# Attention phase rescheduled: second layer norm moved one step earlier, first-step projections issued ahead of the scores, GPSIMD and Sync queues reordered

A Trainium2 kernel in raw Bass for eight cores, reviewed for correctness before it was run.

## The reference

~~~python
import numpy as np
import jax
import jax.numpy as jnp
def _softmax(x, axis=-1):
    return jax.nn.softmax(x, axis=axis)
def _gelu(x):
    return jax.nn.gelu(x, approximate=True)
def _silu(x):
    return jax.nn.silu(x)
def _sigmoid(x):
    return jax.nn.sigmoid(x)
def _layernorm(x, axis=-1, eps=1e-5):
    m = jnp.mean(x, axis=axis, keepdims=True)
    v = jnp.var(x, axis=axis, keepdims=True)
    return (x - m) / jnp.sqrt(v + eps)
def _scatter_add(tgt, idx, src, axis=0):
    return tgt.at[idx].add(src)
def _segment_sum(src, seg, n):
    return jax.ops.segment_sum(src, seg, n)
kernel_name = 'mk_macaron_d1_jaxref_1024_ea94dc'
def setup_inputs(seed: int = 0):
    np.random.seed(seed)
    _w = jnp.asarray
    def _L0_attn_setup():
        import jax, jax.numpy as jnp
        import numpy as np
        HIDDEN = 1024
        HEADS = 16
        HEAD_DIM = HIDDEN // HEADS
        LOCAL = (128, 128)
        ROPE_MAX_POS = LOCAL[0] + LOCAL[1]
        ROPE_BASE = 10000.0
        def make_rope_cache(max_len, dim, base):
            positions = jnp.arange(max_len, dtype=jnp.float32)
            theta = 1.0 / base ** (jnp.arange(0, dim, 2, dtype=jnp.float32) / dim)
            angles = jnp.einsum('i,j->ij', positions, theta)
            return jnp.stack([jnp.cos(angles), jnp.sin(angles)], axis=-1)
        def apply_rope(x, cache):
            S = x.shape[1]
            pos = jnp.arange(S) % cache.shape[0]
            rc = cache[pos][None, :, None, :, :]
            xr = x.reshape(*x.shape[:-1], -1, 2)
            x0, x1 = (xr[..., 0], xr[..., 1])
            c, s = (rc[..., 0], rc[..., 1])
            out = jnp.stack([x0 * c - x1 * s, x1 * c + x0 * s], axis=-1)
            return out.reshape(x.shape)
        def sliding_window_mask(S, window, dtype):
            rel = jnp.arange(S)[:, None] - jnp.arange(S)[None, :]
            inside = (rel >= -window[0]) & (rel <= window[1])
            return jnp.where(inside, jnp.zeros((), dtype), -jnp.inf)[None, None]
        key = jax.random.key(seed)
        k1, k2, k3, k4, k5 = jax.random.split(key, 5)
        B, S = (2, 2048)
        hidden_states = jax.random.normal(k1, (B, S, HIDDEN), dtype=jnp.float32)
        Wqkv_kernel = jax.random.normal(k2, (HIDDEN, 3 * HIDDEN), dtype=jnp.float32) / np.sqrt(HIDDEN)
        Wqkv_bias = jnp.zeros((3 * HIDDEN,), dtype=jnp.float32)
        Wo_kernel = jax.random.normal(k3, (HIDDEN, HIDDEN), dtype=jnp.float32) / np.sqrt(HIDDEN)
        Wo_bias = jnp.zeros((HIDDEN,), dtype=jnp.float32)
        rope_cache = make_rope_cache(ROPE_MAX_POS, HEAD_DIM, ROPE_BASE)
        return {'hidden_states': hidden_states, 'Wqkv_kernel': Wqkv_kernel, 'Wqkv_bias': Wqkv_bias, 'Wo_kernel': Wo_kernel, 'Wo_bias': Wo_bias, 'rope_cache': rope_cache}
    _L0_attn_in = _L0_attn_setup()
    def _L0_ffn_setup():
        import jax, jax.numpy as jnp
        import numpy as np
        DIM = 1024
        def _reference_tuple_inner(x, W_r, W_k, W_v, mu_r, mu_k):
            B, T, C = x.shape
            x_prev = jnp.concatenate([jnp.zeros((B, 1, C), x.dtype), x[:, :-1, :]], axis=1)
            xr = mu_r * x + (1.0 - mu_r) * x_prev
            xk = mu_k * x + (1.0 - mu_k) * x_prev
            r = jax.nn.sigmoid(jnp.einsum('btc,dc->btd', xr, W_r))
            k = jnp.einsum('btc,dc->btd', xk, W_k)
            k_act = jnp.square(jax.nn.relu(k))
            out = r * jnp.einsum('btc,dc->btd', k_act, W_v)
            new_state = x[:, -1, :]
            return (out, new_state)
        key = jax.random.key(seed)
        ks = jax.random.split(key, 6)
        B, T, C = (8, 2048, DIM)
        x = jax.random.normal(ks[0], (B, T, C), dtype=jnp.float32)
        s = 1.0 / np.sqrt(C)
        W_r = jax.random.uniform(ks[1], (C, C), jnp.float32, -s, s)
        W_k = jax.random.uniform(ks[2], (C, C), jnp.float32, -s, s)
        W_v = jax.random.uniform(ks[3], (C, C), jnp.float32, -s, s)
        mu_r = jax.random.uniform(ks[4], (C,), jnp.float32)
        mu_k = jax.random.uniform(ks[5], (C,), jnp.float32)
        return {'x': x, 'W_r': W_r, 'W_k': W_k, 'W_v': W_v, 'mu_r': mu_r, 'mu_k': mu_k}
    _L0_ffn_in = _L0_ffn_setup()
    _d = {
        "L0_attn_hidden_states": _L0_attn_in["hidden_states"],
        "L0_attn_Wqkv_kernel": _L0_attn_in["Wqkv_kernel"],
        "L0_attn_Wqkv_bias": _L0_attn_in["Wqkv_bias"],
        "L0_attn_Wo_kernel": _L0_attn_in["Wo_kernel"],
        "L0_attn_Wo_bias": _L0_attn_in["Wo_bias"],
        "L0_attn_rope_cache": _L0_attn_in["rope_cache"],
        "L0_ffn_W_r": _L0_ffn_in["W_r"],
        "L0_ffn_W_k": _L0_ffn_in["W_k"],
        "L0_ffn_W_v": _L0_ffn_in["W_v"],
        "L0_ffn_mu_r": _L0_ffn_in["mu_r"],
        "L0_ffn_mu_k": _L0_ffn_in["mu_k"],
    }
    _x0 = _d["L0_attn_hidden_states"]
    _d["L0_attn_hidden_states"] = jax.random.normal(jax.random.fold_in(jax.random.key(seed), 1), (4, 4096, 1024), dtype=_x0.dtype)
    del _x0
    return _d
def reference(L0_attn_hidden_states, L0_attn_Wqkv_kernel, L0_attn_Wqkv_bias, L0_attn_Wo_kernel, L0_attn_Wo_bias, L0_attn_rope_cache, L0_ffn_W_r, L0_ffn_W_k, L0_ffn_W_v, L0_ffn_mu_r, L0_ffn_mu_k):
    def _L0_attn_ref(hidden_states, Wqkv_kernel, Wqkv_bias, Wo_kernel, Wo_bias, rope_cache):
        import jax, jax.numpy as jnp
        import numpy as np
        HIDDEN = 1024
        HEADS = 16
        HEAD_DIM = HIDDEN // HEADS
        LOCAL = (128, 128)
        ROPE_MAX_POS = LOCAL[0] + LOCAL[1]
        ROPE_BASE = 10000.0
        def make_rope_cache(max_len, dim, base):
            positions = jnp.arange(max_len, dtype=jnp.float32)
            theta = 1.0 / base ** (jnp.arange(0, dim, 2, dtype=jnp.float32) / dim)
            angles = jnp.einsum('i,j->ij', positions, theta)
            return jnp.stack([jnp.cos(angles), jnp.sin(angles)], axis=-1)
        def apply_rope(x, cache):
            S = x.shape[1]
            pos = jnp.arange(S) % cache.shape[0]
            rc = cache[pos][None, :, None, :, :]
            xr = x.reshape(*x.shape[:-1], -1, 2)
            x0, x1 = (xr[..., 0], xr[..., 1])
            c, s = (rc[..., 0], rc[..., 1])
            out = jnp.stack([x0 * c - x1 * s, x1 * c + x0 * s], axis=-1)
            return out.reshape(x.shape)
        def sliding_window_mask(S, window, dtype):
            rel = jnp.arange(S)[:, None] - jnp.arange(S)[None, :]
            inside = (rel >= -window[0]) & (rel <= window[1])
            return jnp.where(inside, jnp.zeros((), dtype), -jnp.inf)[None, None]
        B, S, _ = hidden_states.shape
        qkv = hidden_states @ Wqkv_kernel + Wqkv_bias
        qkv = qkv.reshape(B, S, 3, HEADS, HEAD_DIM)
        q = qkv[:, :, 0]
        k = qkv[:, :, 1]
        v = qkv[:, :, 2]
        q = apply_rope(q, rope_cache)
        k = apply_rope(k, rope_cache)
        q = jnp.transpose(q, (0, 2, 1, 3))
        k = jnp.transpose(k, (0, 2, 1, 3))
        v = jnp.transpose(v, (0, 2, 1, 3))
        scale = jnp.sqrt(jnp.float32(HEAD_DIM))
        scores = jnp.einsum('bhqd,bhkd->bhqk', q, k) / scale
        mask = sliding_window_mask(S, LOCAL, scores.dtype)
        probs = jax.nn.softmax(scores + mask, axis=-1)
        out = jnp.einsum('bhqk,bhkd->bqhd', probs, v).reshape(B, S, HIDDEN)
        out = out @ Wo_kernel + Wo_bias
        return out
    def _L0_ffn_ref(x, W_r, W_k, W_v, mu_r, mu_k):
        import jax, jax.numpy as jnp
        import numpy as np
        DIM = 1024
        def _reference_tuple_inner(x, W_r, W_k, W_v, mu_r, mu_k):
            B, T, C = x.shape
            x_prev = jnp.concatenate([jnp.zeros((B, 1, C), x.dtype), x[:, :-1, :]], axis=1)
            xr = mu_r * x + (1.0 - mu_r) * x_prev
            xk = mu_k * x + (1.0 - mu_k) * x_prev
            r = jax.nn.sigmoid(jnp.einsum('btc,dc->btd', xr, W_r))
            k = jnp.einsum('btc,dc->btd', xk, W_k)
            k_act = jnp.square(jax.nn.relu(k))
            out = r * jnp.einsum('btc,dc->btd', k_act, W_v)
            new_state = x[:, -1, :]
            return (out, new_state)
        return _reference_tuple_inner(x, W_r, W_k, W_v, mu_r, mu_k)[0]
    x = L0_attn_hidden_states
    x = x + 0.5 * _L0_ffn_ref(_layernorm(x, axis=-1), L0_ffn_W_r, L0_ffn_W_k, L0_ffn_W_v, L0_ffn_mu_r, L0_ffn_mu_k)
    x = x + _L0_attn_ref(_layernorm(x, axis=-1), L0_attn_Wqkv_kernel, L0_attn_Wqkv_bias, L0_attn_Wo_kernel, L0_attn_Wo_bias, L0_attn_rope_cache)
    x = x + 0.5 * _L0_ffn_ref(_layernorm(x, axis=-1), L0_ffn_W_r, L0_ffn_W_k, L0_ffn_W_v, L0_ffn_mu_r, L0_ffn_mu_k)
    return x
~~~

## The kernel before

This version passed the check below.

Parts that the change does not touch are left out, as marked.

~~~python
import numpy as np
import ml_dtypes
import concourse.bass as bass
import concourse.mybir as mybir
from concourse.bass_utils import run_bass_kernel_spmd
from contextlib import ExitStack
F32 = mybir.dt.float32
F16 = mybir.dt.float16
BF16 = mybir.dt.bfloat16
AF = mybir.ActivationFunctionType
ALU = mybir.AluOpType
AX = mybir.AxisListType
AP = bass.AP
NH, HD, DM = 16, 64, 1024
NT = 18
FIRST, LAST = 2, 17
GROUPS = {1: [[0, 1], [2, 3, 4, 5], [6, 7, 8, 9], [10, 11, 12, 13], [14, 15, 16, 17]],
          3: [[2, 3], [4, 5, 6, 7], [8, 9, 10, 11], [12, 13, 14, 15], [16, 17]]}
BLOCKS = {1: ["k0", "r0", "k1", "v0", "r1", "v1", "k2", "r2", "v2", "k3", "r3", "v3", "k4", "r4", "v4"],
          3: ["k0", "r0", "v0", "k1", "r1", "v1", "k2", "r2", "v2", "k3", "r3", "v3", "k4", "r4", "v4"]}
PAIRS = {st: [(g, tl[2 * i:2 * i + 2], 256 * i) for g, tl in enumerate(GROUPS[st]) for i in range(len(tl) // 2)]
         for st in GROUPS}
PAIRS_TO = {st: [sum(1 for p in PAIRS[st] if p[0] <= g) for g in range(len(GROUPS[st]))] for st in GROUPS}
def units_of_ffn():
    order, kind_no = {}, {}
    for st in GROUPS:
        n, kn = 0, {"k": 0, "r": 0, "v": 0}
        for b in BLOCKS[st]:
            kind, g = b[0], int(b[1:])
            subs = range(8) if kind == "k" else [(i, js) for i in range(len(GROUPS[st][g])) for js in range(2)]
            for s in subs:
                order[st, kind, g, s] = n
# ... lines 33 to 35 left out
        for kind in "krv":
            kind_no[st, kind, "all"] = kn[kind]
    return order, kind_no
UN, UK = units_of_ffn()
ORDER_KIND = {st: [None] * sum(1 for key in UN if key[0] == st) for st in GROUPS}
for _key, _n in UN.items():
    ORDER_KIND[_key[0]][_n] = (_key[1], UK[_key])
LN_LIST = [(1, t) for t in range(NT)] + [(2, t) for t in range(8)] + [(2, "H")] + [(2, t) for t in range(8, NT)]
LN_LIST += [(3, t) for t in range(FIRST, LAST + 1)]
LN = {key: n for n, key in enumerate(LN_LIST)}
PE_TRANSPOSED = 6
def tp_of(key):
    n = LN[key]
    if n < PE_TRANSPOSED:
        return "tev", n + 1
    if key == (2, "H"):
        return "hw", 16
    before = sum(1 for m in range(PE_TRANSPOSED, n + 1) if m % 2 == n % 2 and LN_LIST[m] != (2, "H"))
    return f"tp{n % 2}", 16 * before
def slot(ph, t):
    return t % 8 if ph == 1 else (t + 2) % 8
def slot_counts(plan):
    count, at = [0] * 8, {}
    for ph, t in plan:
        count[slot(ph, t)] += 16
        at[ph, t] = count[slot(ph, t)]
    return at
BY_POOL = [(2, t) for t in range(NT)] + [(3, t) for t in range(FIRST, FIRST + 8)]
LD = slot_counts([(1, t) for t in range(NT)] + [(3, t) for t in range(FIRST + 8, LAST + 1)])
LD.update(slot_counts(BY_POOL))
STO = slot_counts([(1, t) for t in range(NT)] + [(3, t) for t in range(FIRST, LAST + 1)])
STO.update(slot_counts([(2, t) for t in range(FIRST, LAST + 1)]))
def ld_sem(ph, t):
    return f"{'ldg' if (ph, t) in BY_POOL else 'ld'}{slot(ph, t)}"
def sto_sem(ph, t):
    return f"{'stg' if ph == 2 else 'sto'}{slot(ph, t)}"
STEPS = 22
def units_of_step(t):
    u = []
    if t < NT:
        u += [("k", 0), ("k", 1)]
        if t >= 1:
            u += [("q", 0), ("q", 1)]
        u += [("v", 0), ("v", 1)]
    if t == 4:
        u += [("b", 0), ("b", 1)]
    if 1 <= t - 4 <= LAST:
        while len(u) < 6:
            u.append(None)
        u += [("o", 0), ("o", 1)]
    return u
U2, EA, EO = {}, {}, {}
U2_LIST = []
for _t in range(STEPS):
    for _u in units_of_step(_t):
        if _u is not None:
            key = (_t,) + _u
            U2[key] = len(U2_LIST)
            U2_LIST.append(key)
            if _u[0] in "bo":
                EO[key] = len(EO) + 1
            else:
                EA[key] = len(EA) + 1
def kv_slot(t):
    return 5 if t == 1 else t % 5
def window(i):
    return [0, 1, 2] if i == 1 else [i - 1, i, i + 1 if i < LAST else 1]
def build_nc():
    nc = bass.Bass("TRN2", target_bir_lowering=False, dynamic_dma_scratch_size=4096)
    dt = nc.dram_tensor
    x0_d = dt("x0", [NT * 128, DM], F32, kind="ExternalInput").ap()
    wqkv_d = dt("wqkv", [DM, 3 * DM], F32, kind="ExternalInput").ap()
    wqkvb_d = dt("wqkvb", [1, 3 * DM], F32, kind="ExternalInput").ap()
    bvt_d = dt("bvt", [128, 8], F32, kind="ExternalInput").ap()
    wo_d = dt("wo", [DM, DM], F32, kind="ExternalInput").ap()
    wob_d = dt("wob", [1, DM], F32, kind="ExternalInput").ap()
    wr_d = dt("wr", [DM, DM], F32, kind="ExternalInput").ap()
    wk_d = dt("wk", [DM, DM], F32, kind="ExternalInput").ap()
    wv_d = dt("wv", [DM, DM], F32, kind="ExternalInput").ap()
    mu_d = dt("mu", [128, 16], F32, kind="ExternalInput").ap()
    cs_d = dt("cs", [128, 2, 3, 64], F32, kind="ExternalInput").ap()
    ident_d = dt("identx", [128, 128], F16, kind="ExternalInput").ap()
    gates_d = dt("gates", [128, 3, 256], BF16, kind="ExternalInput").ap()
    bsel_d = dt("bsel", [128, 1], F32, kind="ExternalInput").ap()
    out_d = dt("out", [16 * 128, DM], F32, kind="ExternalOutput").ap()
    xscr = dt("xscr", [NT * 128, DM], F32).ap()
    nscr = dt("nscr", [NT + 1, 256], F32).ap()
    hscr = dt("hscr", [1, DM], F16).ap()
    st = ExitStack()
    sb = lambda n, s, d: st.enter_context(nc.sbuf_tensor(n, s, d))
# ... lines 126 to 129 left out
    def shared(name, others):
        with ExitStack() as s0:
            tiles = [s0.enter_context(nc.sbuf_tensor(*o)) for o in others]
        return [sb(name, [128, 8, DM], F16)] + tiles
    wo_sb, th1 = shared("wo_sb", [("th1", [128, 4, DM], F32)])
    wq_sb, th3 = shared("wq_sb", [("th3", [128, 4, DM], F32)])
    wka_sb, xk30, xr30 = shared("wka_sb", [("xk30", [128, 8, 512], F16), ("xr30", [128, 8, 512], F16)])
    wva_sb, xk31, xr31 = shared("wva_sb", [("xk31", [128, 8, 512], F16), ("xr31", [128, 8, 512], F16)])
    FFN_W = dict(k=wk_sb, r=wr_sb, v=wv_sb)
    ATT_W = dict(q=wq_sb, k=wka_sb, v=wva_sb, o=wo_sb)
    ln_tm = sb("ln_tm", [128, 2, DM], F16)
    ident = sb("ident", [128, 128], F16)
    row0 = sb("row0", [128, 128], F16)
# ... lines 143 to 160 left out
    FFN_TILES = [("lnf", [128, 2, 8, 272], F16), ("d_fm", [128, 8, 256], F16), ("t_sb", [128, 2, 512], F32),
# ... lines 162 to 164 left out
    ATT_TILES = [("ln2fm", [128, 2, 8, 128], F16), ("bqk", [128, 2 * DM], F16), ("k_tm", [128, DM], F16),
# ... lines 166 to 170 left out
    with ExitStack() as s1:
        for n, s, d in FFN_TILES:
            ffn[n] = s1.enter_context(nc.sbuf_tensor(n, s, d))
    with ExitStack() as s2:
        for n, s, d in ATT_TILES:
            att[n] = s2.enter_context(nc.sbuf_tensor(n, s, d))
    pj = st.enter_context(nc.psum_tensor("pj", [128, 2, 512], F32))
    pv = st.enter_context(nc.psum_tensor("pv", [128, 2, 512], F32))
    sc = st.enter_context(nc.psum_tensor("sc", [128, 2, 1024], F32))
# ... lines 180 to 193 left out
    S = {n: st.enter_context(nc.semaphore(n)) for n in names}
# ... lines 195 to 201 left out
    def gpsimd_program(g):
        own = [0]
        def step(inst):
            own[0] += 1
            return inst.then_inc(S["pl"], 1)
        def weights(dst, src, cols, sem, lo=0, n=DM):
            g.dma_start(dst[:, :, lo:lo + n],
                        AP(src.tensor, cols + lo, [[src.shape[1], 128], [128 * src.shape[1], 8], [1, n]])
                        ).then_inc(S[sem], 16)
        def rstd(n):
            s = n % 4
            g.wait_ge(S["stt"], n + 1)
            step(g.tensor_scalar(mv[:, s, 2:3], mv[:, s, 1:2], 1e-5, None, ALU.add))
            g.wait_ge(S["pl"], own[0])
            g.tensor_tensor(mv[:, s, 3:4], mv[:, s, 2:3], consts[:, 0:1], ALU.pow).then_inc(S["rs"], 1)
        def chunk(dst, src, cols, c, sem):
            g.dma_start(dst[:, c, :], AP(src.tensor, c * 128 * src.shape[1] + cols, [[src.shape[1], 128], [1, DM]])
                        ).then_inc(S[sem], 16)
        def load(ph, t):
            src = xscr[t * 128:(t + 1) * 128, :]
            g.dma_start(xtile(ph, t), src).then_inc(S[ld_sem(ph, t)], 16)
# ... lines 223 to 226 left out
        for n in range(2):
            rstd(n)
        weights(wk_sb, wk_d, 0, "wk1", 512, 512)
        for n in range(2, 4):
            rstd(n)
        weights(wr_sb, wr_d, 0, "wr0", 0, 512)
        weights(wr_sb, wr_d, 0, "wr1", 512, 512)
        weights(wv_sb, wv_d, 0, "wv")
        for n in range(4, 6):
            rstd(n)
        done = 0
        for gr in (2, 3, 4):
            for t in GROUPS[1][gr]:
                rstd(LN[1, t])
            g.wait_ge(S["pc_1"], PAIRS_TO[1][gr])
            upto = {2: 8, 3: 16, 4: 24}[gr]
# ... lines 243 to 250 left out
        for t in range(4):
            g.wait_ge(S[sto_sem(1, t + 10)], STO[1, t + 10])
            g.wait_ge(S[sto_sem(1, t)], STO[1, t])
            load(2, t)
        for t in range(2):
            rstd(LN[2, t])
        g.wait_ge(S["mxr_1"], len(PAIRS[1]))
        g.dma_start(att["bqk"][:, :], AP(wqkvb_d.tensor, 0, [[0, 128], [1, 2 * DM]])).then_inc(S["gb"], 16)
        g.wait_ge(S["mk_1"], UK[1, "k", "all"])
        g.wait_ge(S["mr_1"], UK[1, "r", "all"])
        g.wait_ge(S["rd_1"], UK[1, "v", "all"])
        g.dma_start(bo_in, wob_d).then_inc(S["gc"], 16)
        g.dma_start(att["bvt_sb"][:, :], bvt_d).then_inc(S["gc"], 16)
        for t in range(4, 8):
            g.wait_ge(S[sto_sem(1, t + 10)], STO[1, t + 10])
            g.wait_ge(S[sto_sem(1, t)], STO[1, t])
            load(2, t)
        def stabiliser(i):
            a, b, c = window(i)
            g.wait_ge(S["kq"], i + 2)
            step(g.tensor_scalar(cbt[:, 0:1], kq[:, a, 0:1], kq[:, b, 0:1], kq[:, c, 0:1], ALU.max, ALU.max))
            g.wait_ge(S["pl"], own[0])
            step(g.tensor_tensor(cbt[:, 1:2], cbt[:, 0:1], kq[:, i + 1, 1:2], ALU.mult))
            g.wait_ge(S["pl"], own[0])
            step(g.tensor_tensor(cbt[:, 0:1], cbt[:, 1:2], consts[:, 1:2], ALU.pow))
            g.wait_ge(S["pl"], own[0])
            g.tensor_scalar(cb[:, i:i + 1], cbt[:, 0:1], -0.125, None, ALU.mult).then_inc(S["cb"], 1)
        for t in range(STEPS):
            if t >= 1 and t + 1 < NT:
                rstd(LN[2, t + 1])
            if FIRST <= t - 5 <= LAST:
                j = t - 5
                g.wait_ge(S["eo"], EO[t - 1, "o", 1])
                g.dma_start(xscr[j * 128:(j + 1) * 128, :], xtile(2, j)).then_inc(S[sto_sem(2, j)], 16)
            if t < 4:
                for c in (2 * t, 2 * t + 1):
                    chunk(wo_sb, wo_d, 0, c, "wo")
            if t == 4:
                g.wait_ge(S["ap"], LN[2, 0] + 1)
                load(2, 8)
            if t == 18:
                for u in (2, 3):
                    rstd(LN[3, u])
            if t == 19:
                for u in (4, 5):
                    rstd(LN[3, u])
            if 1 <= t - 2 <= LAST:
                stabiliser(t - 2)
            if 10 <= t + 3 < NT:
                g.wait_ge(S[sto_sem(2, t - 5)], STO[2, t - 5])
                load(2, t + 3)
            if t >= 15:
                g.wait_ge(S[sto_sem(2, t - 5)], STO[2, t - 5])
                g.wait_ge(S[sto_sem(2, t - 13)], STO[2, t - 13])
                load(3, t - 13)
            if t == 6:
                rstd(LN[2, "H"])
                g.wait_ge(S["ap"], LN[2, "H"] + 1)
                load(2, 9)
        g.wait_ge(S["eo"], EO[21, "o", 1])
        g.dma_start(xscr[LAST * 128:(LAST + 1) * 128, :], xtile(2, LAST)).then_inc(S[sto_sem(2, LAST)], 16)
        g.wait_ge(S[sto_sem(2, LAST)], STO[2, LAST])
        g.wait_ge(S[sto_sem(2, 9)], STO[2, 9])
        load(3, 9)
        for u in range(6, LAST + 1):
            rstd(LN[3, u])
        for sn in ("wk0", "wk1", "wr0", "wr1", "wv"):
            g.wait_ge(S[sn], 16)
        for sn in ("wq", "wka", "wva", "wo"):
            g.wait_ge(S[sn], 128)
    def sync_program(y):
        def load(ph, t):
            src = x0_d if ph == 1 else xscr
            y.dma_start(xtile(ph, t), src[t * 128:(t + 1) * 128, :]).then_inc(S[ld_sem(ph, t)], 16)
        def ffn_transpose(stg, t):
            p = next(i for i, pr in enumerate(PAIRS[stg]) if t in pr[1])
            o = 16 + 128 * PAIRS[stg][p][1].index(t)
            y.wait_ge(S["ap"], LN[stg, t] + 1)
            if p >= 2:
                y.wait_ge(S[f"mxr_{stg}"], p - 1)
                y.wait_ge(S[f"pc_{stg}"], p)
            y.dma_start(lnf[:, p % 2, :, o:o + 128], ln_tm[:, LN[stg, t] % 2, :], transpose=True
                        ).then_inc(S[tp_of((stg, t))[0]], 16)
        def ffn_store(stg, t):
            g = next(i for i, tl in enumerate(GROUPS[stg]) if t in tl)
            y.wait_ge(S[f"rd_{stg}"], UK[stg, "v", g, (GROUPS[stg][g].index(t), 1)] + 1)
            dst = xscr[t * 128:(t + 1) * 128, :] if stg == 1 else out_d[(t - FIRST) * 128:(t - FIRST + 1) * 128, :]
            y.dma_start(dst, xtile(stg, t)).then_inc(S[sto_sem(stg, t)], 16)
        def load_after_store(ph, t):
            y.wait_ge(S[sto_sem(ph, t - 8)], STO[ph, t - 8])
            if ph == 3:
                y.wait_ge(S[sto_sem(2, t)], STO[2, t])
            load(ph, t)
        def ffn_sync(stg):
            for g in range(len(GROUPS[stg])):
                for t in GROUPS[stg][g]:
                    ffn_store(stg, t)
                for t in GROUPS[stg][g]:
                    if t + 8 <= LAST:
                        load_after_store(stg, t + 8)
                if g + 2 < len(GROUPS[stg]):
                    for t in GROUPS[stg][g + 2]:
                        ffn_transpose(stg, t)
                if stg == 1 and g == 3:
                    for t in range(2):
                        y.wait_ge(S["ap"], LN[2, t] + 1)
                        if t == 0:
                            y.wait_ge(S["mxr_1"], len(PAIRS[1]))
                        y.dma_start(att["ln2fm"][:, t % 2, :, :], ln_tm[:, LN[2, t] % 2, :], transpose=True
                                    ).then_inc(S[tp_of((2, t))[0]], 16)
        ffn_sync(1)
        for t in range(STEPS):
            if 1 <= t <= NT + 1:
                y.wait_ge(S["nw"], 16 * t)
                if t >= 2:
                    y.wait_ge(S["kq"], t - 1)
                y.dma_start(nall[:, :, :], AP(nscr.tensor, 256 * (t - 1), [[0, 128], [2, 128], [1, 2]])
                            ).then_inc(S["nr"], 16)
            if t >= 1 and t + 1 < NT:
                y.wait_ge(S["ap"], LN[2, t + 1] + 1)
                y.wait_ge(S["mu"], U2[t - 1, "v", 1] + 1)
                y.dma_start(att["ln2fm"][:, (t + 1) % 2, :, :], ln_tm[:, LN[2, t + 1] % 2, :], transpose=True
                            ).then_inc(S[tp_of((2, t + 1))[0]], 16)
            if 1 <= t - 4 <= LAST:
                i = t - 4
                y.wait_ge(S["nm"], 4 * i)
                if i >= 2:
                    y.wait_ge(S["mu"], U2[i + 3, "o", 1] + 1)
                y.dma_start(att["attnfm"][:, :, :], att["attn_tm"][:, i % 2, :], transpose=True
                            ).then_inc(S["ta"], 16)
            if t < NT:
                y.wait_ge(S["rk"], t + 1)
                if t >= 5:
                    y.wait_ge(S["score"], 8 * (t - 4))
                if t == 0:
                    y.wait_ge(S["mu"], 1)
                y.dma_start(att["kT"][:, kv_slot(t), :, :], att["krot"][:, :], transpose=True).then_inc(S["tk"], 16)
            if t <= NT:
                y.wait_ge(S["kn"], min(t + 1, NT))
                if t >= 2:
                    y.wait_ge(S["qn"], t - 1)
                y.dma_start(nscr[t:t + 1, :].rearrange("a (p b) -> (a p) b", b=2), knq[:, t, :]
                            ).then_inc(S["nw"], 16)
            if 1 <= t < NT:
                y.wait_ge(S["rq"], t)
                if t >= 5:
                    y.wait_ge(S["score"], 8 * (t - 4))
                y.dma_start(att["qT"][:, t % 4, :, :], att["qrot"][:, :], transpose=True).then_inc(S["tq"], 16)
            if t == 6:
                y.wait_ge(S["ap"], LN[2, "H"] + 1)
                y.dma_start(hscr, ln_tm[127:128, LN[2, "H"] % 2, :]).then_inc(S["hw"], 16)
            if t == 7:
                y.wait_ge(S["hw"], 16)
                y.dma_start(hraw[:, :], AP(hscr.tensor, 0, [[1, 128], [128, 8]]), allow_slow_non_contiguous=True
                            ).then_inc(S["hr"], 16)
            if t in (18, 19):
                for u in ((2, 3) if t == 18 else (4, 5)):
                    if u == 2:
                        y.wait_ge(S["tk"], 16 * NT)
                        y.wait_ge(S["tq"], 16 * (NT - 1))
                        y.wait_ge(S["mu"], U2[LAST, "v", 1] + 1)
                    ffn_transpose(3, u)
        for t in (6, 7):
            ffn_transpose(3, t)
        ffn_sync(3)
        for t in range(LAST - 7, LAST + 1):
            y.wait_ge(S[sto_sem(3, t)], STO[3, t])
    def transposed(a, t):
        p = t // 2
# ... lines 420 to 425 left out
    def ffn_act(a, stg):
        for b in BLOCKS[stg]:
            kind, g = b[0], int(b[1:])
            n = 128 * len(GROUPS[stg][g])
            if stg == 1 and b == "k0":
                for t in range(4):
# ... lines 432 to 435 left out
            if kind == "k":
                kf = kfb[g % 2]
                for j in range(8):
                    u = UK[stg, "k", g, j]
                    a.wait_ge(S[f"mk_{stg}"], u + 1)
                    if j == 0 and g >= 2:
                        m = len(GROUPS[stg][g - 2]) - 1
                        a.wait_ge(S[f"mv_{stg}"], UK[stg, "v", g - 2, (m, 1)] + 1)
                    a.activation(kf[:, j, 0:n], bank(stg, UN[stg, "k", g, j])[:, 0:n], AF.Relu
# ... lines 445 to 451 left out
            elif kind == "r":
                for i in range(len(GROUPS[stg][g])):
                    for js in range(2):
                        a.wait_ge(S[f"mr_{stg}"], UK[stg, "r", g, (i, js)] + 1)
                        if g >= 1 and i == 0 and js == 0:
                            m = len(GROUPS[stg][g - 1]) - 1
                            a.wait_ge(S[f"ev_{stg}"], UK[stg, "v", g - 1, (m, 1)] + 1)
                        a.activation(thb[stg][:, i, 512 * js:512 * (js + 1)], bank(stg, UN[stg, "r", g, (i, js)]),
                                     AF.Tanh, scale=0.5).then_inc(S[f"er_{stg}"], 1)
    def scalar_program(a):
        def load(t):
            a.dma_start(xtile(1, t), x0_d[t * 128:(t + 1) * 128, :]).then_inc(S[ld_sem(1, t)], 16)
        load(0)
        load(1)
        a.dma_start(ident[:, :], ident_d).then_inc(S["idn"], 16)
        load(2)
        load(3)
        for o, i in ((mu_sb[:, :], mu_d), (bsel_sb[:, :], bsel_d), (gates_sb[:, :, :], gates_d)):
            a.dma_start(o, i).then_inc(S["cst"], 16)
        a.dma_start(t_sb[:, 0, 0:384], cs_d.rearrange("p a b d -> p (a b d)")).then_inc(S["cst"], 16)
        for t in range(4, 8):
            load(t)
        ffn_act(a, 1)
        for t in range(STEPS):
            i = t - 3
            for n in range(8):
                if 1 <= i <= LAST:
                    p = 8 * (i - 1) + n
                    a.wait_ge(S["score"], p + 1)
                    if n == 0:
                        a.wait_ge(S["cb"], i)
                    if p >= 3:
                        a.wait_ge(S["pvd"], p - 2)
                    a.activation(att["probs"][:, p % 3, :].rearrange("p (e k) -> p e k", e=2),
                                 AP(sc, (p % 2) * 1024, [[2048, 128], [512, 2], [1, 384]]), AF.Exp,
                                 bias=cb[:, i:i + 1], scale=0.125).then_inc(S["exp"], 1)
                un = units_of_step(t)
                u = un[n] if n < len(un) else None
                if u is not None and u[0] in "kqv":
                    name, js = u
                    key = (t, name, js)
                    src = pj[:, U2[key] % 2, :]
                    a.wait_ge(S["mu"], U2[key] + 1)
                    if name == "k":
                        if t >= 1:
                            a.wait_ge(S["rk"], t)
                            a.wait_ge(S["sqk"], t)
                        dst = att["k_tm"][:, 512 * js:512 * (js + 1)]
                    elif name == "q":
                        if t >= 2:
                            a.wait_ge(S["rq"], t - 1)
                            a.wait_ge(S["sqq"], t - 1)
# ... lines 504 to 520 left out
        ffn_act(a, 3)
    own = [0]
    def step(inst):
        own[0] += 1
        return inst.then_inc(S["dve"], 1)
    def stats(v, key):
        n = LN[key]
        ph, t = key
        if t == "H":
# ... lines 530 to 534 left out
        for h in range(2):
            step(v.bn_stats(bns[:, n % 2, 6 * h:6 * h + 6], x[:, 512 * h:512 * (h + 1)]))
        v.wait_ge(S["dve"], own[0])
        v.bn_aggr(mv[:, n % 4, 0:2], bns[:, n % 2, :]).then_inc(S["stt"], 1)
    def apply(v, key):
        n = LN[key]
        x = xtile(2, 1) if key[1] == "H" else xtile(*key)
        v.wait_ge(S["rs"], n + 1)
        if n >= 2:
            sem, val = tp_of(LN_LIST[n - 2])
            v.wait_ge(S[sem], val)
        v.tensor_scalar(ln_tm[:, n % 2, :], x, mv[:, n % 4, 0:1], mv[:, n % 4, 3:4], ALU.subtract, ALU.mult
                        ).then_inc(S["ap"], 1)
    def mix_delta(v, stg, p):
        g, tl, o = PAIRS[stg][p]
# ... lines 550 to 552 left out
        for t in tl:
            sem, val = tp_of((stg, t))
            v.wait_ge(S[sem], val)
        if stg == 1 and p == 0:
# ... lines 557 to 560 left out
        elif tl[0] == FIRST:
            v.wait_ge(S["cst"], 64)
            v.tensor_scalar(col, end, bsel_sb[:, 0:1], None, ALU.mult).then_inc(S[f"pc_{stg}"], 1)
        else:
            v.tensor_copy(col, end).then_inc(S[f"pc_{stg}"], 1)
        v.wait_ge(S[f"pc_{stg}"], p + 1)
        step(v.tensor_tensor(d_fm[:, :, :], lnf[:, b, :, 16:272], lnf[:, b, :, 15:271], ALU.subtract))
    def mix_part(v, stg, p, which, lo, hi):
# ... lines 569 to 572 left out
        if lo == 0:
            v.wait_ge(S["dve"], own[0])
            if g >= 2:
                last = 7 if which == "k" else (len(GROUPS[stg][g - 2]) - 1, 1)
# ... lines 577 to 613 left out
    def ffn_groups(v, stg):
        G = GROUPS[stg]
# ... lines 616 to 625 left out
    def vector_program(v):
# ... lines 627 to 655 left out
        def norm(i, r):
# ... lines 657 to 659 left out
            step(v.tensor_scalar(zs[:, 0, :], src(64, 1), 1e-30, None, ALU.max))
            v.wait_ge(S["dve"], own[0])
            step(v.reciprocal(zs[:, 1, :], zs[:, 0, :]))
            v.wait_ge(S["dve"], own[0])
            if r == 0 and i >= 3:
                v.wait_ge(S["ta"], 16 * (i - 2))
# ... lines 666 to 685 left out
        def k_rope_b(t):
            v.wait_ge(S["dve"], own[0])
            if t >= 1:
                v.wait_ge(S["tk"], 16 * t)
# ... lines 690 to 697 left out
        def q_rope_b(t):
            v.wait_ge(S["dve"], own[0])
            if t >= 2:
                v.wait_ge(S["tq"], 16 * (t - 1))
            v.tensor_tensor(att["qrot"][:, :], att["t1"][:, :], att["t2"][:, :], ALU.add).then_inc(S["rq"], 1)
        def max_norm(src, dst, sem, ready, val):
            v.wait_ge(S[ready], val)
            step(v.tensor_reduce(nrm[:, :], src[:, :].rearrange("p (h d) -> p h d", h=NH), AX.X, ALU.add))
            v.wait_ge(S["dve"], own[0])
            v.tensor_reduce(dst, nrm[:, :], AX.X, ALU.max).then_inc(S[sem], 1)
        def spread_norms(t):
            v.wait_ge(S["nr"], 16 * (t + 1))
            v.tensor_reduce(kq[:, t, :], nall[:, :, :].rearrange("p k b -> p b k"), AX.X, ALU.max
                            ).then_inc(S["kq"], 1)
        def out_half(t, js):
            h = slice(512 * js, 512 * (js + 1))
            if t == 4:
                v.wait_ge(S["gc"], 32)
                v.wait_ge(S["mu"], U2[t, "b", js] + 1)
                v.tensor_tensor(att["bo16"][0:1, h], pj[0:1, U2[t, "b", js] % 2, :], bo_in[:, h], ALU.add
                                ).then_inc(S["eo"], 1)
            elif 1 <= t - 4 <= LAST:
                x = xtile(2, t - 4)[:, h]
                v.wait_ge(S["mu"], U2[t, "o", js] + 1)
                v.tensor_tensor(x, pj[:, U2[t, "o", js] % 2, :], x, ALU.add).then_inc(S["eo"], 1)
        def attended(i):
            return 1 <= i <= LAST
        for t in range(STEPS):
            i = t - 3
            if attended(i):
                gate(i, 0)
            if attended(i - 1):
                norm(i - 1, 2)
            if t >= 1 and t + 1 < NT:
                stats(v, (2, t + 1))
            if attended(i):
                gate(i, 1)
            if t >= 1 and t + 1 < NT:
                apply(v, (2, t + 1))
            if attended(i):
                gate(i, 2)
            if attended(i - 1):
                norm(i - 1, 3)
            if t < NT:
                k_bias(t)
                k_rope_a(t)
            if t == 18:
                stats(v, (3, 2))
                stats(v, (3, 3))
            if t == 19:
                stats(v, (3, 4))
                stats(v, (3, 5))
            if t == 20:
                mix_part(v, 3, 0, "r", 0, 4)
            if attended(i):
                gate(i, 3)
            if t < NT:
                k_rope_b(t)
            if t == 18:
                apply(v, (3, 2))
                apply(v, (3, 3))
            if t == 19:
                mix_delta(v, 3, 0)
            if t == 20:
                mix_part(v, 3, 0, "r", 4, 8)
            if attended(i):
                gate(i, 4)
                norm(i, 0)
            if t < NT:
                max_norm(att["sqn"], knq[:, t, 0:1], "kn", "sqk", t + 1)
            if 1 <= t < NT:
                q_bias(t)
            if t == 19:
                apply(v, (3, 4))
                apply(v, (3, 5))
            if attended(i):
                gate(i, 5)
            if 1 <= t <= NT + 1:
                spread_norms(t - 1)
            if 1 <= t < NT:
                q_rope_a(t)
            if t == 19:
                mix_part(v, 3, 0, "k", 0, 4)
            if t == 20:
                mix_delta(v, 3, 1)
            if attended(i):
                gate(i, 6)
                norm(i, 1)
            if 1 <= t < NT:
                q_rope_b(t)
            if t == 19:
                mix_part(v, 3, 0, "k", 4, 8)
            out_half(t, 0)
            if attended(i):
                gate(i, 7)
            if 1 <= t < NT:
                max_norm(att["sqn"], knq[:, t + 1, 1:2], "qn", "sqq", t)
            out_half(t, 1)
            if t == 6:
                stats(v, (2, "H"))
                apply(v, (2, "H"))
            if t == 9:
                v.wait_ge(S["hr"], 16)
                v.tensor_scalar(AP(hcol, 0, [[8, 128], [1, 8], [1, 1]]),
                                AP(hraw, 0, [[8, 128], [1, 8], [1, 1]]),
                                bsel_sb[:, 0:1], None, ALU.mult).then_inc(S["hc"], 1)
        mix_part(v, 3, 1, "k", 0, 8)
        norm_pair(v, 3, 6, 7)
        mix_part(v, 3, 1, "r", 0, 8)
        mix(v, 3, 2)
        ffn_groups(v, 3)
    def transpose(t, i):
        t.wait_ge(S["ap"], i + 1)
        if i == 0:
            t.wait_ge(S["idn"], 16)
        if i >= 2:
            t.wait_ge(S["tev"], i - 1)
        for c in range(8):
            last = t.matmul(sc[:, i % 2, 128 * c:128 * (c + 1)], ln_tm[:, i % 2, 128 * c:128 * (c + 1)], ident[:, :],
                            start=True, stop=True)
        last.then_inc(S["tpe"], 1)
    def ffn_pe(t, stg):
        for b in BLOCKS[stg]:
            kind, g = b[0], int(b[1:])
            tl = GROUPS[stg][g]
            n = 128 * len(tl)
            subs = range(8) if kind == "k" else [(i, js) for i in range(len(tl)) for js in range(2)]
            if stg == 1 and b == "k0":
                for i in range(4):
# ... lines 827 to 831 left out
            for s in subs:
# ... lines 833 to 853 left out
                elif stg == 3:
                    t.wait_ge(S["exp"], 8 * LAST)
                    t.wait_ge(S["nm"], 4 * LAST)
                    if u >= 6:
                        t.wait_ge(S["eo"], EO[21, "o", u - 6])
# ... lines 859 to 870 left out
    def tensor_program(t):
        ffn_pe(t, 1)
        def scores(i, n):
# ... lines 874 to 879 left out
            for ci, w in enumerate(window(i)):
                for e in range(2):
                    h = slice(64 * e, 64 * e + 64)
                    last = t.matmul(sc[:, p % 2, 512 * e + 128 * ci:512 * e + 128 * (ci + 1)],
                                    att["kT"][h, kv_slot(w), n, :], att["qT"][h, i % 4, n, :], start=True, stop=True)
            last.then_inc(S["score"], 1)
        def values(i, n):
# ... lines 887 to 889 left out
            if n == 0:
                t.wait_ge(S["ea"], EA[min(i + 1, LAST), "v", 1])
            if n % 2 == 0 and q >= 2:
                t.wait_ge(S["nm"], q - 1)
# ... lines 894 to 900 left out
            last.then_inc(S["pvd"], 1)
        def unit(s, name, js):
            key = (s, name, js)
            u = U2[key]
            if s == 0 and js == 0:
                t.wait_ge(S["wka" if name == "k" else "wva"], 128)
            if s == 1 and name == "q" and js == 0:
                t.wait_ge(S["wq"], 128)
            if name == "k" and js == 0:
                sem, val = tp_of((2, s))
                t.wait_ge(S[sem], val)
            if name == "b" and js == 0:
# ... lines 913 to 918 left out
            if u < 2:
                t.wait_ge(S["ev_1"], UK[1, "v", "all"])
            elif U2_LIST[u - 2][1] in "bo":
                t.wait_ge(S["eo"], EO[U2_LIST[u - 2]])
            else:
                t.wait_ge(S["ea"], EA[U2_LIST[u - 2]])
            ps = pj[:, u % 2, :]
            for c in range(8):
                cols = slice(512 * js, 512 * (js + 1))
                if name == "b":
                    last = t.matmul(ps[0:1, :], att["bvt_sb"][:, c:c + 1], wo_sb[:, c, cols],
                                    start=(c == 0), stop=(c == 7))
                elif name == "o":
                    if c == 0:
                        t.matmul(ps, row0[:, :], att["bo16"][:, cols], start=True, stop=False)
                    last = t.matmul(ps, att["attnfm"][:, c, :], wo_sb[:, c, cols],
                                    start=False, stop=(c == 7))
                else:
                    last = t.matmul(ps, att["ln2fm"][:, s % 2, c, :], ATT_W[name][:, c, cols],
                                    start=(c == 0), stop=(c == 7))
            last.then_inc(S["mu"], 1)
        for s in range(STEPS):
            un = units_of_step(s)
            for n in range(8):
                if 1 <= s - 3 <= LAST:
                    scores(s - 3, n)
                if n < len(un) and un[n] is not None:
                    unit(s, *un[n])
                p = 8 * (s - 4) + n - 2
                if 0 <= p < 8 * LAST:
                    values(p // 8 + 1, p % 8)
        ffn_pe(t, 3)
    with nc.Block() as block:
        @block.tensor
        def _(t):
            tensor_program(t)
        @block.vector
        def _(v):
            vector_program(v)
        @block.scalar
        def _(a):
            scalar_program(a)
# ... lines 961 to 966 left out
    st.close()
    return nc
def host_prep(inputs):
    x = np.ascontiguousarray(inputs["L0_attn_hidden_states"], dtype=np.float32)
# ... lines 971 to 983 left out
    wqkv_p = wqkv[:, colperm].copy()
    wqkvb_p = wqkvb[colperm][None, :].copy()
    bvt = wqkvb[2048:].reshape(8, 128).T.copy()
    mu = np.concatenate([mu_r.reshape(8, 128).T, mu_k.reshape(8, 128).T], axis=1).copy()
    half = lambda a: np.concatenate([a, a], axis=1).reshape(2, 128, 64)
    cos, sin = half(rope[:, :, 0]), half(rope[:, :, 1])
    i = np.arange(128)
    gA = (i[:, None] >= i[None, :]).astype(np.float32)
    gC = (i[:, None] <= i[None, :]).astype(np.float32)
    interior = np.concatenate([gA, gC], axis=1)
    first = np.concatenate([np.zeros_like(gA), gC], axis=1)
    last = np.concatenate([gA, np.zeros_like(gC)], axis=1)
    in_maps = []
    for core in range(8):
# ... lines 998 to 1010 left out
        cs = np.stack([np.stack([cos[0], cos[1], cos[p1]], axis=1),
                       np.stack([sin[0], sin[1], sin[p1]], axis=1)], axis=1).copy()
        in_maps.append(dict(
            x0=xs, wqkv=wqkv_p, wqkvb=wqkvb_p, bvt=bvt, wo=wo, wob=wob[None, :].copy(),
            wr=wr, wk=wk, wv=wv, mu=mu, cs=cs, identx=np.eye(128, dtype=np.float16), gates=np.ascontiguousarray(gates), bsel=bsel))
    return in_maps
_NC_CACHE = None
def kernel(**inputs):
    global _NC_CACHE
    in_maps = host_prep(inputs)
    if _NC_CACHE is None:
        _NC_CACHE = build_nc()
# ... lines 1023 to 1029 left out
~~~

## The change

The attention phase runs as 22 software-pipelined steps over five engines. The change computes the second layer norm two tiles ahead instead of one. At step 4, the first with scores, it issues the k and q projections before those scores, so that TensorE and ScalarE have work while the first softmax bias is still being formed. GPSIMD spreads the loads of tiles 4 to 7 over steps 0 to 3 and issues refills before the stabiliser. Sync transposes the next normalised tile at the head of each step, and the halo row's statistics move to the end of step 5.

~~~diff
--- before.py
+++ after.py
@@ -69,27 +69,29 @@
     return f"{'ldg' if (ph, t) in BY_POOL else 'ld'}{slot(ph, t)}"
 def sto_sem(ph, t):
     return f"{'stg' if ph == 2 else 'sto'}{slot(ph, t)}"
 STEPS = 22
-def units_of_step(t):
-    u = []
+def units_at(t, n):
+    own = []
     if t < NT:
-        u += [("k", 0), ("k", 1)]
+        own += [("k", 0), ("k", 1)]
         if t >= 1:
-            u += [("q", 0), ("q", 1)]
-        u += [("v", 0), ("v", 1)]
-    if t == 4:
-        u += [("b", 0), ("b", 1)]
-    if 1 <= t - 4 <= LAST:
-        while len(u) < 6:
-            u.append(None)
-        u += [("o", 0), ("o", 1)]
+            own += [("q", 0), ("q", 1)]
+        own += [("v", 0), ("v", 1)]
+    ahead = 4 if t == 4 else 0
+    if n < 0:
+        return own[:ahead]
+    u = own[ahead + n:ahead + n + 1]
+    if n >= 6 and t == 4:
+        u = u + [("b", n - 6)]
+    if n >= 6 and 1 <= t - 4 <= LAST:
+        u = u + [("o", n - 6)]
     return u
 U2, EA, EO = {}, {}, {}
 U2_LIST = []
 for _t in range(STEPS):
-    for _u in units_of_step(_t):
-        if _u is not None:
+    for _n in range(-1, 8):
+        for _u in units_at(_t, _n):
             key = (_t,) + _u
             U2[key] = len(U2_LIST)
             U2_LIST.append(key)
             if _u[0] in "bo":
@@ -260,12 +262,8 @@
         g.wait_ge(S["mr_1"], UK[1, "r", "all"])
         g.wait_ge(S["rd_1"], UK[1, "v", "all"])
         g.dma_start(bo_in, wob_d).then_inc(S["gc"], 16)
         g.dma_start(att["bvt_sb"][:, :], bvt_d).then_inc(S["gc"], 16)
-        for t in range(4, 8):
-            g.wait_ge(S[sto_sem(1, t + 10)], STO[1, t + 10])
-            g.wait_ge(S[sto_sem(1, t)], STO[1, t])
-            load(2, t)
         def stabiliser(i):
             a, b, c = window(i)
             g.wait_ge(S["kq"], i + 2)
             step(g.tensor_scalar(cbt[:, 0:1], kq[:, a, 0:1], kq[:, b, 0:1], kq[:, c, 0:1], ALU.max, ALU.max))
@@ -275,16 +273,22 @@
             step(g.tensor_tensor(cbt[:, 0:1], cbt[:, 1:2], consts[:, 1:2], ALU.pow))
             g.wait_ge(S["pl"], own[0])
             g.tensor_scalar(cb[:, i:i + 1], cbt[:, 0:1], -0.125, None, ALU.mult).then_inc(S["cb"], 1)
         for t in range(STEPS):
-            if t >= 1 and t + 1 < NT:
-                rstd(LN[2, t + 1])
+            if t == 6:
+                rstd(LN[2, "H"])
+            if t + 2 < NT:
+                rstd(LN[2, t + 2])
+            if t < 4:
+                g.wait_ge(S[sto_sem(1, t + 14)], STO[1, t + 14])
+                g.wait_ge(S[sto_sem(1, t + 4)], STO[1, t + 4])
+                load(2, t + 4)
             if FIRST <= t - 5 <= LAST:
                 j = t - 5
                 g.wait_ge(S["eo"], EO[t - 1, "o", 1])
                 g.dma_start(xscr[j * 128:(j + 1) * 128, :], xtile(2, j)).then_inc(S[sto_sem(2, j)], 16)
-            if t < 4:
-                for c in (2 * t, 2 * t + 1):
+            if 1 <= t <= 4:
+                for c in (2 * t - 2, 2 * t - 1):
                     chunk(wo_sb, wo_d, 0, c, "wo")
             if t == 4:
                 g.wait_ge(S["ap"], LN[2, 0] + 1)
                 load(2, 8)
@@ -293,21 +297,20 @@
                     rstd(LN[3, u])
             if t == 19:
                 for u in (4, 5):
                     rstd(LN[3, u])
-            if 1 <= t - 2 <= LAST:
-                stabiliser(t - 2)
+            if t == 6:
+                g.wait_ge(S["ap"], LN[2, "H"] + 1)
+                load(2, 9)
             if 10 <= t + 3 < NT:
                 g.wait_ge(S[sto_sem(2, t - 5)], STO[2, t - 5])
                 load(2, t + 3)
             if t >= 15:
                 g.wait_ge(S[sto_sem(2, t - 5)], STO[2, t - 5])
                 g.wait_ge(S[sto_sem(2, t - 13)], STO[2, t - 13])
                 load(3, t - 13)
-            if t == 6:
-                rstd(LN[2, "H"])
-                g.wait_ge(S["ap"], LN[2, "H"] + 1)
-                load(2, 9)
+            if 1 <= t - 2 <= LAST:
+                stabiliser(t - 2)
         g.wait_ge(S["eo"], EO[21, "o", 1])
         g.dma_start(xscr[LAST * 128:(LAST + 1) * 128, :], xtile(2, LAST)).then_inc(S[sto_sem(2, LAST)], 16)
         g.wait_ge(S[sto_sem(2, LAST)], STO[2, LAST])
         g.wait_ge(S[sto_sem(2, 9)], STO[2, 9])
@@ -358,20 +361,22 @@
                             y.wait_ge(S["mxr_1"], len(PAIRS[1]))
                         y.dma_start(att["ln2fm"][:, t % 2, :, :], ln_tm[:, LN[2, t] % 2, :], transpose=True
                                     ).then_inc(S[tp_of((2, t))[0]], 16)
         ffn_sync(1)
+        def ln2_transpose(t):
+            y.wait_ge(S["ap"], LN[2, t] + 1)
+            y.wait_ge(S["mu"], U2[t - 2, "v", 1] + 1)
+            y.dma_start(att["ln2fm"][:, t % 2, :, :], ln_tm[:, LN[2, t] % 2, :], transpose=True
+                        ).then_inc(S[tp_of((2, t))[0]], 16)
         for t in range(STEPS):
+            if t >= 2 and t + 1 < NT:
+                ln2_transpose(t + 1)
             if 1 <= t <= NT + 1:
                 y.wait_ge(S["nw"], 16 * t)
                 if t >= 2:
                     y.wait_ge(S["kq"], t - 1)
                 y.dma_start(nall[:, :, :], AP(nscr.tensor, 256 * (t - 1), [[0, 128], [2, 128], [1, 2]])
                             ).then_inc(S["nr"], 16)
-            if t >= 1 and t + 1 < NT:
-                y.wait_ge(S["ap"], LN[2, t + 1] + 1)
-                y.wait_ge(S["mu"], U2[t - 1, "v", 1] + 1)
-                y.dma_start(att["ln2fm"][:, (t + 1) % 2, :, :], ln_tm[:, LN[2, t + 1] % 2, :], transpose=True
-                            ).then_inc(S[tp_of((2, t + 1))[0]], 16)
             if 1 <= t - 4 <= LAST:
                 i = t - 4
                 y.wait_ge(S["nm"], 4 * i)
                 if i >= 2:
@@ -384,8 +389,10 @@
                     y.wait_ge(S["score"], 8 * (t - 4))
                 if t == 0:
                     y.wait_ge(S["mu"], 1)
                 y.dma_start(att["kT"][:, kv_slot(t), :, :], att["krot"][:, :], transpose=True).then_inc(S["tk"], 16)
+            if t == 0:
+                ln2_transpose(2)
             if t <= NT:
                 y.wait_ge(S["kn"], min(t + 1, NT))
                 if t >= 2:
                     y.wait_ge(S["qn"], t - 1)
@@ -473,10 +480,10 @@
             load(t)
         ffn_act(a, 1)
         for t in range(STEPS):
             i = t - 3
-            for n in range(8):
-                if 1 <= i <= LAST:
+            for n in range(-1, 8):
+                if n >= 0 and 1 <= i <= LAST:
                     p = 8 * (i - 1) + n
                     a.wait_ge(S["score"], p + 1)
                     if n == 0:
                         a.wait_ge(S["cb"], i)
@@ -484,12 +491,11 @@
                         a.wait_ge(S["pvd"], p - 2)
                     a.activation(att["probs"][:, p % 3, :].rearrange("p (e k) -> p e k", e=2),
                                  AP(sc, (p % 2) * 1024, [[2048, 128], [512, 2], [1, 384]]), AF.Exp,
                                  bias=cb[:, i:i + 1], scale=0.125).then_inc(S["exp"], 1)
-                un = units_of_step(t)
-                u = un[n] if n < len(un) else None
-                if u is not None and u[0] in "kqv":
-                    name, js = u
+                for name, js in units_at(t, n):
+                    if name in "bo":
+                        continue
                     key = (t, name, js)
                     src = pj[:, U2[key] % 2, :]
                     a.wait_ge(S["mu"], U2[key] + 1)
                     if name == "k":
@@ -727,14 +733,16 @@
             if attended(i):
                 gate(i, 0)
             if attended(i - 1):
                 norm(i - 1, 2)
-            if t >= 1 and t + 1 < NT:
-                stats(v, (2, t + 1))
+            if t == 6:
+                apply(v, (2, "H"))
+            if t + 2 < NT:
+                stats(v, (2, t + 2))
             if attended(i):
                 gate(i, 1)
-            if t >= 1 and t + 1 < NT:
-                apply(v, (2, t + 1))
+            if t + 2 < NT and t != 6:
+                apply(v, (2, t + 2))
             if attended(i):
                 gate(i, 2)
             if attended(i - 1):
                 norm(i - 1, 3)
@@ -752,8 +760,10 @@
             if attended(i):
                 gate(i, 3)
             if t < NT:
                 k_rope_b(t)
+            if t == 6:
+                apply(v, (2, t + 2))
             if t == 18:
                 apply(v, (3, 2))
                 apply(v, (3, 3))
             if t == 19:
@@ -771,9 +781,9 @@
                 apply(v, (3, 4))
                 apply(v, (3, 5))
             if attended(i):
                 gate(i, 5)
-            if 1 <= t <= NT + 1:
+            if 4 <= t <= NT + 1:
                 spread_norms(t - 1)
             if 1 <= t < NT:
                 q_rope_a(t)
             if t == 19:
@@ -792,11 +802,12 @@
                 gate(i, 7)
             if 1 <= t < NT:
                 max_norm(att["sqn"], knq[:, t + 1, 1:2], "qn", "sqq", t)
             out_half(t, 1)
-            if t == 6:
+            if 1 <= t < 4:
+                spread_norms(t - 1)
+            if t == 5:
                 stats(v, (2, "H"))
-                apply(v, (2, "H"))
             if t == 9:
                 v.wait_ge(S["hr"], 16)
                 v.tensor_scalar(AP(hcol, 0, [[8, 128], [1, 8], [1, 1]]),
                                 AP(hraw, 0, [[8, 128], [1, 8], [1, 1]]),
@@ -937,16 +948,15 @@
                     last = t.matmul(ps, att["ln2fm"][:, s % 2, c, :], ATT_W[name][:, c, cols],
                                     start=(c == 0), stop=(c == 7))
             last.then_inc(S["mu"], 1)
         for s in range(STEPS):
-            un = units_of_step(s)
-            for n in range(8):
-                if 1 <= s - 3 <= LAST:
+            for n in range(-1, 8):
+                if n >= 0 and 1 <= s - 3 <= LAST:
                     scores(s - 3, n)
-                if n < len(un) and un[n] is not None:
-                    unit(s, *un[n])
+                for name, js in units_at(s, n):
+                    unit(s, name, js)
                 p = 8 * (s - 4) + n - 2
-                if 0 <= p < 8 * LAST:
+                if n >= 0 and 0 <= p < 8 * LAST:
                     values(p // 8 + 1, p % 8)
         ffn_pe(t, 3)
     with nc.Block() as block:
         @block.tensor
~~~

## The check

The check is the build for the chip, then a run in the instruction-level simulator with its race detector on. The run must end, and the outputs must be finite and agree with the reference within bounds. The ways it can end:

A. it passes
B. a data race: two accesses to the same memory (SBUF, PSUM or DRAM) that nothing orders, a PSUM bank conflict among them
C. a semaphore race: a wait that different increments can meet, or an increment or clear that is not ordered with a wait and can change what the wait sees
D. deadlock or hang: instructions wait on each other for ever, whether the build finds the cycle, the simulator stops, or the run times out
E. NaN or inf turns up in an output or on the way
F. wrong values: finite, but they differ from the reference by more than the check allows
G. a read of memory that was never written or still holds another tile's data, or an access out of bounds
H. the build refuses the kernel: no space, an operand or instruction that the hardware rules do not allow, or a check of the builder such as low-precision accumulation
I. the chip stops the program with an error

## The review, before the run

**Unit order.** `units_at(t, n)` is walked for n = -1..7 by the numbering loop, TensorE and ScalarE alike.
- Step 4 gives k0 k1 q0 q1 at n=-1, v0 and v1 at n=0 and 1, and b0 and b1 at n=6 and 7.
- Steps 5 to 17 give k k q q v v o o, and steps 18 to 21 give only o at 6 and 7.
- The flattened list equals the old one, so every `U2`, `EA` and `EO` number is unchanged. `scores` and `values` are guarded by `n >= 0`.

**Layer-norm counters.** `stt`, `rs` and `ap` are waited as n+1, so the order must follow `LN_LIST`: (2,7)=25, H=26, (2,8)=27.
- VectorE stats: (2,7) early in step 5, H at its end, (2,8) in step 6.
- VectorE apply: (2,7) in step 5; H, then (2,8) after `k_rope_b`, in step 6.
- GPSIMD: at t=6 `rstd` of H, then of (2,8).
- All three agree, and the last tile, 17, falls at t=15 on both engines.

**`ln_tm` (two slots).** Apply n waits for the transpose of n-2.
- (2,t+2) at step t needs (2,t), which Sync issues at the head of step t-1. (2,2) is issued in step 0.
- H needs (2,6), at Sync step 5. (2,8) needs (2,7), at Sync step 6.
- (2,9) needs `hw`, at the end of Sync step 6, before VectorE step 7 asks for it.

**`ln2fm` (two slots).** `ln2_transpose(t)` waits for `U2[t - 2, "v", 1] + 1`, the last reader of that slot. Tiles 2 to 17 are each transposed once: t=0, then t=2..16.

**x tiles.**
- `load(2, t + 4)` keeps both store waits (`t + 14`, `t + 4`). Tiles 4 to 7 are issued at steps 0 to 3 and used at 2 to 5.
- Tile 8 is issued at step 4 and used at 6. Tile 9 is issued at 6, after `ap` of H, and used at 7.
- Tile t+3 is issued at step t, after the store of t-5, and used at t+1. This is one step tighter than before, but its waits reach back only to VectorE step t-1's `eo`.
- Phase-1 stores for later rows are covered by the per-slot totals waited in earlier loads.

**Halo tile.** `out_half(5, 1)` finishes tile 1 before `stats(v, (2, "H"))` at the end of step 5. Tile 9 replaces it only after `ap` of H.

**Norms and stabiliser.**
- `spread_norms(2)` ends VectorE step 3 and brings `kq` to 3. `stabiliser(1)` waits for 3 at GPSIMD step 3, and the first Exp waits for `cb` 1 at step 4.
- Later, `stabiliser(t-2)` needs `kq` = t from the middle of VectorE step t. The stores and loads now ahead of it need only step t-1's `eo` and DMA completions, so no cycle forms.
- The `nall` read still waits for `kq` t-1.

**Weights.** Chunks 0 to 7 of `wo` go out at steps 1 to 4. The last pair follows `rstd` of (2,6), which needs only gate(1,0). The b unit comes at n=6, so this closes.

**Step 4 cycle hunt.**
- The early k and q evacuations wait for `rk` 4, `sqk` 4, `rq` 3 and `sqq` 3, all from step 3.
- v0 and v1 wait for the evacuations of q0 and q1 at n=-1.
- `pj` is still guarded by the unit two back.

**DMA semaphores.** The tp0, tp1, nw, nr and ldg waits each meet one outstanding increment per stage. `wo` and `gc` are waited only at their totals. Crossbar transposes in this phase all come from Sync.

**Numerics, shapes, allocation.** Unchanged.

**Least trust.** The ScalarE lines after the q branch are hidden. They probably hold the squares behind `sqk` and `sqq`, which must follow `k_bias`, after gate 2 on VectorE. If those squares hang on n, they are safe. If they hang on the v unit, step 4 now reaches them at n=0, before the Exp that gate 1 needs, and the kernel would hang. `sqn` also needs q's square after gate 4, where a position by n is the more natural choice. The hidden H branch of `stats` must wait on step 5's `eo`, not step 6's.

Chances: A 79%, B 5%, C 2%, D 10%, E 0.5%, F 1.5%, G 1%, H 0.5%, I 0.5%.

Forecast: A

## The result

The version passed the check. It also gave the right result on a Trainium2 chip.

## Which parts matter

Each of these was run through the same check:

- the change without its part at lines 264 to 286 (from `for t in range(4, 8):`) of the kernel before: deadlocked ("DeadlockException: Deadlock detected! / simulate(): machine quiescent with 5 timeline(s) still parked — deadlock: /   core 0 I-1340: parked on SemWait { wait: SyncWait { sync_type: semaphore, id: 181, ant_name: Some("ea"), wait_mode: sem_ge_imm, wait_value: Some(21), wait_reg: None }, receive_overhead_ns: 12 }")
- the change without its part at lines 369 to 478 (from `if t >= 1 and t + 1 < NT:`) of the kernel before: failed with a data race ("RaceCondition: Single-core race (core 0) / WRITE(ln2fm) without proper synchronization with prior op WRITE(ln2fm) that updates tp1 to 128, but this WRITE only waited on tp1 >= 112. Both are SDMA packets (numbered per (queue, engine) ring, over the whole run, in the order their producers registered them): prior is packets on HWDGE queue of SP (qSPDynamicHW) engines 0,1,2,3,4,5,6,7,8,9,10,11,12,13,14,15 (#49 on engine 0); current is packets on HWDGE queue of SP (qSPDynamicHW) engines 0,1,2,3,4,5,6,7,8,9,10,11,12,13,14,15 (#51 on engine 0): the two DMAs spr")

## Why

**Layer norm two tiles ahead.** In step t, VectorE runs `stats(v, (2, t + 2))` and then `apply(v, (2, t + 2))`, which waits on `rs`. GPSIMD supplies `rs` through `rstd(LN[2, t + 2])` near the head of its step t. Its `stabiliser(t - 2)` comes last in that step and waits for `kq` = t, which `spread_norms(t - 1)` raises later in VectorE's step t. So `rstd` must stand ahead of the stabiliser and name the same tile as the apply.

The first part-run shows what happens otherwise. With lines 264 to 286 restored, GPSIMD's step t runs `rstd(LN[2, t + 1])` while VectorE stays two tiles ahead. By count:
- VectorE in step 3 waits in `apply` of (2,5).
- GPSIMD has that `rstd` in step 4. Before it, in step 3, stands `stabiliser(1)`, waiting for `kq` 3.
- The third `kq` increment is `spread_norms(2)`, at the end of VectorE's step 3, behind the waiting apply.

The printed wait fits. `EA` gives 4 to step 0 and 6 to each of steps 1 to 3, so 21 is v0 of step 3. TensorE's k0 of step 4 asks for it through `EA[U2_LIST[u - 2]]`. The message names no engine, and what held ScalarE before v0 is in left-out lines. That run also drops the `rstd` of H entirely; by this count it stopped before reaching that.

**Halo order at step 6.** `stt` and `rs` are plain counts, so H (26) must precede (2,8) (27). VectorE takes H's statistics at the end of step 5, and in step 6 applies H before `stats` of (2,8). GPSIMD runs `rstd` of H, then of (2,8). Swapping those two would make GPSIMD wait for `stt` 28, while VectorE waits for `rs` 27 ahead of the stats that give 28: a deadlock (not run).

**`ln2fm`.** `ln2_transpose(t)` waits for `U2[t - 2, "v", 1] + 1`, the last TensorE read of that slot, and for `ap`. Tile 2 goes at t=0 and tiles 3 to 17 at t=2 to 16, each once.

The second part-run restores the old block but keeps the new call at the head of the step. From t=2, tile t+1 is then transposed twice. (2,3) is number 21, and the odd numbers from 7 to 21 make 8, so `tp1` reaches 128. That is the prior write in the message. The second write waits on nothing that covers it: each copy's own waits are `ap` and `mu`, and the `nw` and `kq` waits that Sync passes between the two do not depend on the first copy.

**Step 4 reordering.** Numbering, TensorE and ScalarE all walk `range(-1, 8)` over `units_at`, and the flattened list is the old one. So `U2`, `EA` and `EO` keep their values and `pj[:, u % 2, :]` keeps its guard. In the printed lines the early k and q evacuations wait, besides `mu`, for step 3's `rk`, `sqk`, `rq` and `sqq`. If ScalarE alone kept `range(8)`, step 4's k and q would never be evacuated. The second part-run includes that reversion, but stopped on the `ln2fm` race, so this was not tested on its own.

**x tiles.** `load(2, t + 4)` keeps both store waits. `load(2, 9)` waits for `ap` of H, the last use of tile 1 in that slot. In the new order `rstd` of (2,8) also stands ahead of that load, and it waits for statistics that VectorE takes after the apply of H; what dropping the `ap` wait alone would do was not run.

**Not settled.** No run isolates the n=-1 part, the later `apply` of (2,8), the moved loads or the moved `spread_norms`. The left-out ScalarE lines are vouched for only by the pass and the chip run. Whether the schedule is faster is not shown.

## On a chip

The chip run gave the right result, so this kernel is not left resting on the simulator alone. The Trainium skill, "DMA: Bandwidth & Descriptors", says that crossbar transposes in flight from two streams can corrupt both outputs silently; in the printed code every transposing DMA is issued from Sync, so there is one such stream. One chip run does not show that every timing is safe.

## The review in hindsight

The forecast was right. Two steps decided it: matching the order of `stats`, `rstd` and `apply` across VectorE and GPSIMD with real numbers (25, 26, 27), and counting each tile's transpose once with its `U2[t - 2, "v", 1] + 1` wait. The two part-runs broke in these areas.

One step was looser than it reads. The review says the stores and loads ahead of the stabiliser "need only step t-1's `eo` and DMA completions". At t=6 that is not so: `load(2, 9)` waits for `ap` of H, which VectorE raises in step 6 itself. It is harmless because `apply(v, (2, "H"))` stands before gate 1, ahead of that step's `spread_norms`.

The review also did not spell out that `rstd(LN[2, t + 2])` must precede `stabiliser(t - 2)`, which is the cycle the first part-run hit. It noted that the tile orders agree and that the last tile falls in the same step on both engines.

Its least-trusted place, the left-out ScalarE lines, was a fair doubt that the printed code could not close.

## What to carry to other kernels

When a pipeline stage is moved one tile earlier, move every engine's share of it together, and check on each in-order engine what stands ahead of the producer. In the first run above, a producer one trip late sat behind a wait that its own consumer's engine had yet to satisfy, and the kernel deadlocked. When a DMA moves to a new place, count that each tile is issued exactly once: a copy left in the old place raced with the new one in the second run. A part-run that stops early does not settle what the other pieces it reverted would do.
